# A change to a kernel

A Trainium2 kernel in Tile. Each change is traced through the code before it is run; then its result is given, and at the end why.

## The inputs

From the reference program:

~~~python
kernel_name = 'mk_adaln_ffn_d2_seqx_r4_058f0b'
~~~

The reference program's inputs, by name, type and shape:

~~~text
x: float32 [32, 64, 1024]
itok_B_0_7: int32 [32]
itok_B_78_3631: int32 [32]
L0_cond_W: float32 [1024, 1024]
L0_cond_Wr: float32 [8, 1024]
L0_cond_A: float32 [8, 16, 1024]
L0_cond_B: float32 [8, 1024, 16]
L0_ffn_Wq: float32 [64, 1024]
L0_ffn_Wr: float32 [48, 64]
L0_ffn_aux_keys: float32 [256, 64]
L0_ffn_aux_values: float32 [256, 1024]
L0_ffn_Wvd: float32 [64, 1024]
L0_ffn_Wvu: float32 [1024, 64]
L0_ffn_Wu1: float32 [256, 1024]
L0_ffn_bu1: float32 [256]
L0_ffn_Wu2: float32 [1, 256]
L0_ffn_bu2: float32 [1]
L0_ffn_gate_w1: float32 []
L0_ffn_gate_bias: float32 []
L0_ffn_log_rel: float32 [256]
L1_cond_log_dt: float32 [64]
L1_cond_C: float32 [64, 64, 2]
L1_cond_log_A_real: float32 [64, 64]
L1_cond_A_imag: float32 [64, 64]
L1_cond_D: float32 [64]
L1_ffn_c1_w: float32 [16, 1024]
L1_ffn_c2_w: float32 [3584, 16]
L1_ffn_w1: float32 [3584, 1024]
L1_ffn_w2t: float32 [3584, 1024]
~~~

## The kernel

This version passes the check below.

~~~python
import dataclasses
import math
from contextlib import ExitStack
import numpy as np
import concourse.bass as bass
import concourse.tile as tile
from concourse import mybir
from concourse.bass import ds
from concourse._compat import with_exitstack
from concourse.masks import make_identity
F32 = mybir.dt.float32
F32R = mybir.dt.float32r
BF16 = mybir.dt.bfloat16
F16 = mybir.dt.float16
I32 = mybir.dt.int32
AF = mybir.ActivationFunctionType
ALU = mybir.AluOpType
AX = mybir.AxisListType
PE = mybir.EngineType.PE
PSUM = bass.MemoryType.PSUM
DRAM = bass.MemoryType.DRAM
P = 128
KT = 8
NCH = 4
CT = 512
NH = 64
NB = 32
KZ = 1152
KOFF = 127
RG = 4
NG = 7
BIG = 1.0e30
MARK = -3.0e38
MAGIC = 12582912.0
TWO_PI = 6.283185
INV2PI = 1.0 / (2.0 * math.pi)
def _bits12(v):
    m, e = math.frexp(v)
    return math.ldexp(round(m * 4096.0) / 4096.0, e)
C_H = _bits12(INV2PI)
C_M = _bits12(INV2PI - C_H)
C_L = INV2PI - C_H - C_M
LN2_H = 0.693359375
LN2_L = math.log(2.0) - LN2_H
@with_exitstack
def _program(ctx: ExitStack, tc: tile.TileContext, a: dict, out: bass.AP):
    nc = tc.nc
    V, S, G, T, D = nc.vector, nc.scalar, nc.gpsimd, nc.tensor, nc.sync
    def f(ap):
        return ap.bitcast(F32)
    const = ctx.enter_context(tc.tile_pool(name="const", bufs=1))
    ps = ctx.enter_context(tc.tile_pool(name="ps", bufs=2, space=PSUM))
    dram = ctx.enter_context(tc.tile_pool(name="dram", bufs=1, space=DRAM))
    def psum(tag, name, bufs=2):
        return ps.tile([P, CT], F32, tag=tag, name=name, bufs=bufs)
    def split(src, hi, lo, lo_eng):
        S.copy(hi, src)
        lo_eng.tensor_tensor(out=lo, in0=src, in1=f(hi), op=ALU.subtract)
    XC = dram.tile([NCH, P, 8, KT, NH], F32, name="XC")
    Y = dram.tile([NCH, KT, P, CT], F32, name="Y")
    KZS = dram.tile([NH, 2, KZ], F16, name="KZS")
    WTS = dram.tile([KT, P, 2, KT * P], F32, name="WTS")
    WVS = dram.tile([P, 2, KT * P], F32, name="WVS")
    W1S = dram.tile([28, P, 2, KT * P], F16, name="W1S")
    W2S = dram.tile([NG, KT, P, 2, RG * P], F16, name="W2S")
    C2S = dram.tile([NG, P, CT], F32, name="C2S")
    sh = ctx.enter_context(tc.tile_pool(name="sh", bufs=2))
    ident = const.tile([P, P], F32, name="ident")
    make_identity(nc, ident)
    identr = const.tile([P, P], F32R, name="identr")
    V.tensor_copy(identr, ident)
    lmask = const.tile([P, KT, NB], F32, name="lmask")
    perm = const.tile([1, NB], I32, name="perm")
    kc = const.tile([1, NCH], I32, name="kc")
    wn = const.tile([P, 57], F32, name="wn")
    xn = const.tile([P, 32], F32, name="xn")
    yn = const.tile([P, 16], F32, name="yn")
    up = const.tile([P, 8], F32, name="up")
    dn = const.tile([P, 8], F32, name="dn")
    fac = const.tile([P, NH], F32, name="fac")
    low = const.tile([P, 16, 64], F32, name="low")
    ga = const.tile([P, 16], F32, name="ga")
    zs = const.tile([P, 16], F32, name="zs")
    iK = const.tile([P, NH], F32, name="iK")
    ones = const.tile([P, P], F32, name="ones")
    V.memset(ones, 1.0)
    expo = const.tile([P, NH], I32, name="expo")
    G.iota(expo, pattern=[[0, NH]], base=0x7F800000, channel_multiplier=0)
    keep = const.tile([P, CT], BF16, name="keep")
    V.memset(keep, 1.0)
    V.memset(keep.rearrange("p (n s) -> p n s", s=64)[:, :, 0:1], 0.0)
    def t2k(tag, name, dt=F32, bufs=2):
        return sh.tile([P, CT], dt, tag=tag, name=name, bufs=bufs)
    def t1k(tag, name, bufs=2):
        return sh.tile([P, 256], F32, tag=tag, name=name, bufs=bufs)
    def ts(o, i, s1_, op0, s2_=None, op1=None):
        if op1 is None:
            V.tensor_scalar(out=o, in0=i, scalar1=s1_, scalar2=None, op0=op0)
        else:
            V.tensor_scalar(out=o, in0=i, scalar1=s1_, scalar2=s2_, op0=op0, op1=op1)
    def tt(o, x, y, op):
        V.tensor_tensor(out=o, in0=x, in1=y, op=op)
    def stt(o, x, s, y, op0, op1):
        V.scalar_tensor_tensor(out=o, in0=x, scalar=s, in1=y, op0=op0, op1=op1)
    def pow2(up, down, bound, n):
        ts(down, bound, 1.0e-30, ALU.max)
        e = down.bitcast(I32)
        tt(e, e, expo[:, :n], ALU.bitwise_and)
        ts(up.bitcast(I32), e, -1.0, ALU.mult, float((254 + 14) << 23), ALU.add)
        ts(e, e, float(14 << 23), ALU.subtract)
    def pmax(m, n, name):
        pt = psum("m", name)
        T.transpose(pt[0:n, 0:P], m, ident)
        mm = sh.tile([8, 1], F32, tag="mm", name="mm" + name)
        V.tensor_reduce(out=mm[0:n], in_=pt[0:n, 0:P], axis=AX.X, op=ALU.max)
        dg = sh.tile([8, 8], F32, tag="dg", name="dg" + name)
        ts(dg[0:n, 0:n], ident[0:n, 0:n], mm[0:n], ALU.mult)
        T.matmul(pt[:, P : P + n], ones[0:n, :], dg[0:n, 0:n], start=True, stop=True, skip_group_check=True)
        return pt[:, P : P + n]
    def root(o, i):
        S.activation(o, i, AF.Sqrt)
        ts(o, o, 1.02, ALU.mult)
    def w_stage(pool, shape, src, scr, tag, name, bufs, eng):
        st_ = pool.tile([P, 1088], F32, tag="stg", name="s" + name)
        n = math.prod(shape[2:])
        D.dma_start(st_[:, :n], src)
        w = pool.tile(shape, F32R, tag=tag, name=name, bufs=bufs)
        split(st_[:, :n], w[:, 0], w[:, 1], eng)
        if scr is not None:
            G.dma_start(scr, f(w))
        return w
    pa_ctx = ExitStack()
    ac = pa_ctx.enter_context(tc.tile_pool(name="ac", bufs=1))
    kp = pa_ctx.enter_context(tc.tile_pool(name="kp", bufs=1))
    aw = pa_ctx.enter_context(tc.tile_pool(name="aw", bufs=2))
    def load(pool, shape, src, name, tag=None, dt=F32, bufs=None):
        t = pool.tile(shape, dt, tag=tag or name, name=name, bufs=bufs)
        D.dma_start(t, src)
        return t
    def stage(shape, src, name):
        t = aw.tile([P, 1088], F32, tag="stg", name=name)
        n = math.prod(shape[1:])
        v = t[: shape[0], :n]
        if len(shape) == 3:
            v = v.rearrange("p (a b) -> p a b", b=shape[2])
        D.dma_start(v, src)
        return v
    awr = ac.tile([P, KT, 272], F32R, name="awr")
    uqh = ac.tile([P, KT, 322], F32R, name="uqh")
    uql = ac.tile([P, KT, 320], F32R, name="uql")
    bth = ac.tile([P, 1024], F32R, name="bth")
    btl = ac.tile([P, 1024], F32R, name="btl")
    xk = {}
    wk = {}
    lenc = load(ac, [NB, 1], a["lenc"], "lenc", dt=I32)
    lens = load(ac, [NB, NB], a["lens"], "lens", dt=I32)
    langs = load(ac, [NB, 1], a["langs"], "langs", dt=I32)
    sf = ac.tile([NB, 4], F32, name="sf")
    lcol, gcol, bcol, rank = (sf[:, i : i + 1] for i in range(4))
    V.tensor_copy(lcol, lenc)
    V.tensor_copy(gcol, langs)
    si = ac.tile([NB, NB + 1], I32, name="si")
    G.iota(si[:, 0:NB], pattern=[[1, NB]], base=0, channel_multiplier=0)
    G.iota(si[:, NB : NB + 1], pattern=[[0, 1]], base=0, channel_multiplier=1)
    V.tensor_copy(bcol, si[:, NB : NB + 1])
    io = ac.tile([NB, NB], F32, name="io")
    V.tensor_copy(io, si[:, 0:NB])
    lrow = ac.tile([NB, NB], F32, name="lrow")
    V.tensor_copy(lrow, lens)
    so = ac.tile([NB, NB], F32, name="so")
    ts(so, lrow, lcol, ALU.is_equal)
    stt(so, io, bcol, so, ALU.is_lt, ALU.mult)
    stt(so, lrow, lcol, so, ALU.is_gt, ALU.add)
    V.tensor_reduce(out=rank, in_=so, axis=AX.X, op=ALU.add)
    slot = ac.tile([NB, NB], F32, name="slot")
    ts(slot, io, rank, ALU.is_equal)
    psl = psum("m", "psl")
    sw = ac.tile([NB, 2, P], F32, name="sw")
    V.tensor_copy(sw[:, 0, :], bcol.to_broadcast([NB, P]))
    V.tensor_copy(sw[:, 1, :], lcol.to_broadcast([NB, P]))
    T.matmul(psl[:, 0:NB], sw[:, 0, :], slot, start=True, stop=True)
    T.matmul(psl[:, NB : 2 * NB], sw[:, 1, :], slot, start=True, stop=True, skip_group_check=True)
    V.tensor_copy(perm, psl[0:1, 0:NB])
    lensf = ac.tile([P, NB], F32, name="lensf")
    V.tensor_copy(lensf, psl[:, NB : 2 * NB])
    li = ac.tile([P, KT], I32, name="li")
    G.iota(li, pattern=[[P, KT]], base=0, channel_multiplier=0)
    lf = ac.tile([P, KT], F32, name="lf")
    V.tensor_copy(lf, li)
    kq_ = ac.tile([1, NCH, KT], F32, name="kq_")
    tt(kq_, lensf[0:1, 0:NB:8].unsqueeze(2).to_broadcast([1, NCH, KT]), lf[0:1, :].unsqueeze(1).to_broadcast([1, NCH, KT]), ALU.is_gt)
    kf = ac.tile([1, NCH], F32, name="kf")
    V.tensor_reduce(out=kf, in_=kq_, axis=AX.X, op=ALU.add)
    ts(kf, kf, -1.0, ALU.add, 0.0, ALU.max)
    V.tensor_copy(kc, kf)
    ei = ac.tile([NB, 8], F32, name="ei")
    ts(ei, io[:, 0:8], gcol, ALU.is_equal, 5.0, ALU.mult)
    lbias = ac.tile([P, 16, 8], F32, name="lbias")
    def prep_lang(c):
        pl = psum("m", f"plang{c}")
        for t in range(4):
            e = aw.tile([NB, 2, NH], F32, tag="le", name=f"le{c}_{t}")
            s0 = c * 8 + t * 2
            V.tensor_copy(e, slot[:, s0 : s0 + 2].unsqueeze(2).to_broadcast([NB, 2, NH]))
            T.matmul(pl[:, t * 8 : t * 8 + 8], e.rearrange("b s h -> b (s h)"), ei, start=True, stop=True, skip_group_check=True)
        V.tensor_copy(lbias[:, c * 4 : c * 4 + 4, :], pl[:, 0:32].rearrange("p (t e) -> p t e", e=8))
    def load_x(c, q):
        h = aw.tile([P, 2, CT], F32R, tag="xh", name=f"xh{c}_{q}", bufs=5)
        l = aw.tile([P, 2, CT], F32R, tag="xl", name=f"xl{c}_{q}", bufs=5)
        for s in range(0, 8, 2):
            t = t2k("xr", f"xs{c}_{q}_{s}", bufs=3).rearrange("p (s k h) -> p s k h", s=4, k=2)[:, 0:2]
            for j in range(2):
                D.dma_start(t[:, j], a["xb"][ds(bslot[c * 8 + s + j], 1), :, 2 * q : 2 * q + 2].rearrange("o p k h -> (o p) k h"))
            hs = slice(s * NH, (s + 2) * NH)
            split(t.rearrange("p s k h -> p k s h"), h[:, :, hs].rearrange("p k (s h) -> p k s h", h=NH), l[:, :, hs].rearrange("p k (s h) -> p k s h", h=NH), V)
        for k in range(2):
            xk[c, q * 2 + k] = (h[:, k, :], l[:, k, :])
    bslot = {}
    def load_slots(c):
        for s in range(8):
            bslot[c * 8 + s] = nc.sync.value_load(perm[0:1, c * 8 + s : c * 8 + s + 1], min_val=0, max_val=NB - 1)
    def load_w(c, o):
        if c == 0:
            wk[c, o] = w_stage(aw, [P, 2, KT * P], a["WT"][o], WTS[o], "wt", f"wt{c}_{o}", 2, V)
        else:
            wk[c, o] = aw.tile([P, 2, KT * P], F32R, tag="wt", name=f"wt{c}_{o}", bufs=2)
            D.dma_start(f(wk[c, o]), WTS[o])
    st = stage([P, KT, 136], a["AWr"], "awrs")
    split(st, awr[:, :, 0:136], awr[:, :, 136:272], V)
    load_slots(0)
    for q in range(4):
        load_x(0, q)
    load_w(0, 0)
    st = stage([P, 1024], a["Bt"], "bts")
    split(st, bth, btl, G)
    def prep_uq():
        V.tensor_copy(uqh[:, :, 320:322], ones[:, 0:16].rearrange("p (k t) -> p k t", t=2))
        for k0, k1 in ((0, 3), (3, 6), (6, 8)):
            st = stage([P, k1 - k0, 320], a["U1Q"][:, k0:k1, :], f"uqs{k0}")
            split(st, uqh[:, k0:k1, 0:320], uql[:, k0:k1, :], G)
    lrel = load(ac, [P, 256], a["lrel"], "lrel")
    bu1 = load(ac, [P, 256], a["bu1"], "bu1")
    wu2 = load(ac, [P, 256], a["Wu2"], "wu2")
    sc = load(ac, [P, 3], a["sc"], "sc")
    mkh = ac.tile([P, CT], F32R, name="mkh")
    mkl = ac.tile([P, CT], F32R, name="mkl")
    vvm = ac.tile([P, 2, 256], F32R, name="vvm")
    s1 = ac.tile([P, 16], F32, name="s1")
    s2 = ac.tile([P, 16], F32, name="s2")
    le = ac.tile([P, 16], F32, name="le")
    def prep_mask():
        lj = ac.tile([P, KT], I32, name="lj")
        G.iota(lj, pattern=[[P, KT]], base=0, channel_multiplier=1)
        lg_ = ac.tile([P, KT], F32, name="lg_")
        V.tensor_copy(lg_, lj)
        for i in range(KT):
            ts(lmask[:, i, :], lensf, lg_[:, i : i + 1], ALU.is_gt)
    def prep_memory():
        kw = stage([P, 432], a["kw"], "kw")
        keysT, wr2T, wr2d = kw[:, 0:256], kw[0:64, 256:304], kw[0:48, 304:432]
        mkt = aw.tile([P, 1088], F32, tag="stg", name="mkt")
        mkf, rkT = mkt[:, 0:CT], mkt[0:48, CT : CT + 256]
        pr = psum("m", "prk")
        T.matmul(pr[:48, :256], wr2T, keysT[:64, :], start=True, stop=True)
        S.copy(rkT, pr[:48, :256])
        pm = psum("m", "pmk")
        T.matmul(pm[:, :256], wr2d, rkT, start=True, stop=True)
        ts(mkf[:, :256], pm[:, :256], 1.0 / math.sqrt(48.0), ALU.mult)
        ts(mkf[:, 256:], keysT, 0.125, ALU.mult)
        split(mkf, mkh, mkl, V)
        pv = psum("m", "pvv")
        for k0, k1 in ((0, 3), (3, 6), (6, 8)):
            st = stage([P, k1 - k0, 320], a["avw"][:, k0:k1, :], f"avs{k0}")
            for k in range(k0, k1):
                for s in range(2):
                    T.matmul(pv[:, s * 256 : s * 256 + 64], st[:, k - k0, s * P : (s + 1) * P], st[:, k - k0, 256:320], start=k == 0 and s == 0, stop=k == KT - 1 and s == 1, skip_group_check=True)
        for s in range(2):
            src = pv[:, s * 256 : s * 256 + 64]
            S.copy(vvm[:, s, 0:64], src)
            tt(vvm[:, s, 64:128], src, f(vvm[:, s, 0:64]), ALU.subtract)
        V.tensor_copy(vvm[:, :, 128:256], f(vvm[:, :, 0:128]))
    def prep_pred():
        st = stage([P, KT * P], a["c1rep"], "c1s")
        V.tensor_reduce(out=wn[:, 56:57], in_=st, axis=AX.X, op=ALU.max, apply_absolute_value=True)
        for j in range(0, NG, 2):
            n = min(2, NG - j)
            st = stage([P, n, CT], a["c2st"][:, j : j + n, :], f"c2s{j}")
            for i in range(n):
                ct = t2k("xr", f"c2r{j + i}", F32R, 3)
                S.copy(ct, st[:, i])
                G.tensor_tensor(out=ct[64:128, :], in0=st[64:128, i], in1=f(ct[64:128, :]), op=ALU.subtract)
                D.dma_start(C2S[j + i], f(ct))
    def norms(j):
        st = stage([P, 1024], a["w1n"][j] if j < 28 else a["w2n"][j - 28], f"wn{j}")
        jk = aw.tile([P, 1024], BF16, tag="sq", name=f"junk{j}")
        S.activation(jk, st, AF.Square, accum_out=wn[:, j : j + 1])
    def w_scales():
        m3 = aw.tile([P, 3], F32, name="m3", bufs=1)
        for i in range(2):
            V.tensor_reduce(out=m3[:, i : i + 1], in_=wn[:, i * 28 : i * 28 + 28], axis=AX.X, op=ALU.max)
        V.tensor_copy(m3[:, 2:3], wn[:, 56:57])
        pm = pmax(m3, 3, "pwn")
        b3 = aw.tile([P, 3], F32, name="b3", bufs=1)
        root(b3[:, 0:2], pm[:, 0:2])
        V.tensor_copy(b3[:, 2:3], pm[:, 2:3])
        pow2(up[:, 0:3], dn[:, 0:3], b3, 3)
    _knum = [0]
    def kt(shape, tag, dt=F32, bufs=1):
        _knum[0] += 1
        return kp.tile(shape, dt, tag=tag, name=f"{tag}_{_knum[0]}", bufs=bufs)
    def rnd(o, i):
        ts(o, i, MAGIC, ALU.add)
        ts(o, o, MAGIC, ALU.subtract)
    def expm1_parts(x, n):
        q, r, p_ = (kt([P, 2 * NH], f"e_{i}")[:, :n] for i in "qrp")
        si = kt([P, 2 * NH], "e_i", I32)[:, :n]
        em = kt([P, 2 * NH], "e_em")[:, :n]
        ex = kt([P, 2 * NH], "e_ex", bufs=2)[:, :n]
        ts(q, x, -87.0, ALU.max, 88.0, ALU.min)
        ts(r, q, 1.0 / math.log(2.0), ALU.mult)
        rnd(p_, r)
        stt(r, p_, -LN2_H, q, ALU.mult, ALU.add)
        stt(r, p_, -LN2_L, r, ALU.mult, ALU.add)
        ts(q, p_, 127.0, ALU.add, 8388608.0, ALU.mult)
        V.tensor_copy(si, q)
        s = si.bitcast(F32)
        cs = [1.0 / math.factorial(i) for i in range(1, 10)]
        ts(p_, r, cs[8], ALU.mult, cs[7], ALU.add)
        for i in range(6, -1, -1):
            tt(p_, p_, r, ALU.mult)
            ts(p_, p_, cs[i], ALU.add)
        tt(p_, p_, r, ALU.mult)
        tt(p_, p_, s, ALU.mult)
        ts(q, s, -1.0, ALU.add)
        tt(em, p_, q, ALU.add)
        tt(ex, p_, s, ALU.add)
        return em, ex
    def wrap(o, i):
        r = kt(list(i.shape), f"wr{i.shape[-1]}_{len(i.shape)}")
        rnd(r, i)
        tt(o, i, r, ALU.subtract)
    dre = fh = fl = al_ = be_ = offs = qf = pf = kd = dpd = None
    def prep_k():
        nonlocal dre, fh, fl, al_, be_, offs, qf, pf, kd, dpd
        half = slice(0, 64), slice(64, 128)
        ldt = load(kp, [P, NH], a["ldt"], "ldt")
        lar = load(kp, [P, NH], a["lAr"], "lar")
        aim = load(kp, [P, NH], a["Aim"], "aim")
        c0t = load(kp, [P, NH], a["C0"], "c0t")
        c1t = load(kp, [P, NH], a["C1"], "c1t")
        dpd = load(kp, [P, 16], a["Dp"], "dpd")
        lg = kt([P, 2 * NH], "lg")
        V.tensor_copy(lg[:, :NH], ldt)
        V.tensor_copy(lg[:, NH:], lar)
        _, ex = expm1_parts(lg, 2 * NH)
        dt = kt([P, NH], "dt")
        V.tensor_copy(dt, ex[:, :NH])
        are = kt([P, NH], "are")
        ts(are, ex[:, NH:], -1.0, ALU.mult)
        dre = kt([P, NH], "dre")
        tt(dre, are, dt, ALU.mult)
        dim_ = kt([P, NH], "dim")
        tt(dim_, aim, dt, ALU.mult)
        em, ex = expm1_parts(dre, NH)
        ah = kt([P, NH], "ah", F32R)
        V.tensor_copy(ah, dim_)
        al = kt([P, NH], "al")
        tt(al, dim_, f(ah), ALU.subtract)
        fh = kt([P, NH], "fh")
        fl = kt([P, NH], "fl")
        t0 = kt([P, NH], "t0")
        t1 = kt([P, NH], "t1")
        ts(t0, f(ah), C_H, ALU.mult)
        rnd(t1, t0)
        tt(t0, t0, t1, ALU.subtract)
        ts(t1, t0, 4096.0, ALU.mult)
        rnd(t1, t1)
        ts(fh, t1, 1.0 / 4096.0, ALU.mult)
        tt(fl, t0, fh, ALU.subtract)
        ts(t0, al, C_H, ALU.mult)
        rnd(t1, t0)
        tt(t0, t0, t1, ALU.subtract)
        ts(t1, f(ah), C_M, ALU.mult)
        tt(t0, t0, t1, ALU.add)
        ts(t1, f(ah), C_L, ALU.mult)
        stt(t1, al, C_M, t1, ALU.mult, ALU.add)
        tt(t0, t0, t1, ALU.add)
        tt(fl, fl, t0, ALU.add)
        th = kt([P, NH], "th")
        tt(th, fh, fl, ALU.add)
        wrap(th, th)
        sn = kt([P, NH], "sn")
        S.activation(sn, th, AF.Sin, scale=TWO_PI)
        sh = kt([P, NH], "sh")
        S.activation(sh, th, AF.Sin, scale=TWO_PI / 2)
        nr = kt([P, NH], "nr")
        ni = kt([P, NH], "ni")
        tt(sh, sh, sh, ALU.mult)
        ts(t0, sh, -2.0, ALU.mult, 1.0, ALU.add)
        tt(nr, em, t0, ALU.mult)
        stt(nr, sh, -2.0, nr, ALU.mult, ALU.add)
        tt(ni, ex, sn, ALU.mult)
        br = kt([P, NH], "br")
        bi = kt([P, NH], "bi")
        tt(t0, nr, are, ALU.mult)
        tt(t1, ni, aim, ALU.mult)
        tt(br, t0, t1, ALU.add)
        tt(t0, ni, are, ALU.mult)
        tt(t1, nr, aim, ALU.mult)
        tt(bi, t0, t1, ALU.subtract)
        tt(t0, are, are, ALU.mult)
        tt(t1, aim, aim, ALU.mult)
        tt(t0, t0, t1, ALU.add)
        V.reciprocal(t0, t0)
        ts(t0, t0, 2.0, ALU.mult)
        tt(br, br, t0, ALU.mult)
        tt(bi, bi, t0, ALU.mult)
        ctr = kt([P, NH], "ctr")
        cti = kt([P, NH], "cti")
        tt(t0, br, c0t, ALU.mult)
        tt(t1, bi, c1t, ALU.mult)
        tt(ctr, t0, t1, ALU.subtract)
        tt(t0, br, c1t, ALU.mult)
        tt(t1, bi, c0t, ALU.mult)
        tt(cti, t0, t1, ALU.add)
        stt(t0, ctr, -1.0, ctr, ALU.mult, ALU.max)
        stt(t1, cti, -1.0, cti, ALU.mult, ALU.max)
        tt(t0, t0, t1, ALU.add)
        pb_ = psum("m", "pbound")
        T.matmul(pb_[:, :NH], ones, t0, start=True, stop=True)
        drep = load(kp, [P, NH], a["Drep"], "drep")
        stt(t1, drep, -1.0, drep, ALU.mult, ALU.max)
        tt(t1, t1, pb_[:, :NH], ALU.add)
        sK = kt([P, NH], "sK")
        pow2(sK, iK, t1, NH)
        for j in range(4):
            js = slice(j * 32, (j + 1) * 32)
            tt(dpd[js, :], dpd[js, :], sK[js, j::4], ALU.mult)
        tt(ctr, ctr, sK, ALU.mult)
        tt(cti, cti, sK, ALU.mult)
        al_ = kt([P, NH], "alpha")
        be_ = kt([P, NH], "beta")
        V.tensor_copy(al_[half[0], :], ctr[half[0], :])
        ts(al_[half[1], :], cti[half[1], :], -1.0, ALU.mult)
        ts(be_[half[0], :], cti[half[0], :], -1.0, ALU.mult)
        ts(be_[half[1], :], ctr[half[1], :], -1.0, ALU.mult)
        offs = kt([P, 1], "offs")
        V.memset(offs[half[0], :], 0.25)
        V.memset(offs[half[1], :], 0.0)
        qi = kt([P, 32], "qi", I32)
        G.iota(qi, pattern=[[1, 32]], base=0, channel_multiplier=0)
        qf = kt([P, 32], "qf")
        V.tensor_copy(qf, qi)
        pf = kt([P, 32], "pf")
        ts(pf, qf, 32.0, ALU.mult)
        zero = kt([NH, 2, KOFF + 1], "zero", F16)
        V.memset(zero, 0.0)
        D.dma_start(KZS[:, :, 0:KOFF], zero[:, :, 0:KOFF])
        kd = kt([P, 16, 32], "kd")
    HB = 4
    def ktables(hb):
        hs = slice(hb * HB, (hb + 1) * HB)
        sh3 = [P, HB, 32]
        def bh(t):
            return t[:, hs].unsqueeze(2).to_broadcast(sh3)
        def bq(t):
            return t.unsqueeze(1).to_broadcast(sh3)
        def angle(o, idx):
            x = kt(sh3, "x1")
            tt(x, bh(fh), bq(idx), ALU.mult)
            wrap(x, x)
            tt(o, bh(fl), bq(idx), ALU.mult)
            tt(o, o, x, ALU.add)
        zq = kt(sh3, "zq", bufs=2)
        tr = kt(sh3, "tr", bufs=2)
        an = kt(sh3, "an")
        de = kt(sh3, "de", bufs=2)
        angle(an, qf)
        ts(an, an, offs, ALU.add)
        wrap(an, an)
        S.activation(zq, an, AF.Sin, scale=TWO_PI)
        tt(de, bh(dre), bq(qf), ALU.mult)
        S.activation(de, de, AF.Exp)
        tt(zq, zq, de, ALU.mult)
        an2 = kt(sh3, "an")
        angle(an2, pf)
        wrap(an2, an2)
        S.activation(tr, an2, AF.Sin, scale=TWO_PI)
        co = kt(sh3, "co", bufs=2)
        ts(an2, an2, 0.25, ALU.add)
        wrap(an2, an2)
        S.activation(co, an2, AF.Sin, scale=TWO_PI)
        tt(co, co, bh(al_), ALU.mult)
        tt(tr, tr, bh(be_), ALU.mult)
        tt(tr, tr, co, ALU.add)
        de2 = kt(sh3, "de", bufs=2)
        tt(de2, bh(dre), bq(pf), ALU.mult)
        S.activation(de2, de2, AF.Exp)
        tt(tr, tr, de2, ALU.mult)
        return tr, zq
    def kblocks(hb, tr, zq):
        for g2 in range(HB // 4):
            g = hb * (HB // 4) + g2
            pk = psum("m", f"pk{g}")
            T.matmul(
                pk[:, :P],
                tr[:, g2 * 4 : g2 * 4 + 4, :].rearrange("p h q -> p (h q)"),
                zq[:, g2 * 4 : g2 * 4 + 4, :].rearrange("p h q -> p (h q)"),
                start=True,
                stop=True,
            )
            for j in range(4):
                V.tensor_copy(kd[j * 32 : (j + 1) * 32, g, :], pk[j * 32 : (j + 1) * 32, j * 32 : (j + 1) * 32])
    def kstore():
        tt(kd[:, :, 0], kd[:, :, 0], dpd, ALU.add)
        khl = kt([P, 2, 16, 32], "khl", F16)
        S.copy(khl[:, 0], kd)
        tt(khl[:, 1], kd, khl[:, 0], ALU.subtract)
        for j in range(4):
            for i in range(2):
                d3 = bass.AP(tensor=KZS.tensor, offset=KZS.offset + j * 2 * KZ + i * KZ + KOFF, ap=[[32, 32], [8 * KZ, 16], [1, 32]])
                D.dma_start(d3, khl[j * 32 : (j + 1) * 32, i])
    tm = {}
    def gates(c):
        hg = []
        for t in range(4):
            pg = psum("m", f"pg{c}_{t}")
            for k in range(KT):
                for i in range(2):
                    T.matmul(pg[:, :272], xk[c, k][i][:, t * P : (t + 1) * P], awr[:, k, :], start=k == 0 and i == 0, stop=k == KT - 1 and i == 1)
            s = aw.tile([P, 136], F32, tag="gs", name=f"gs{c}_{t}")
            S.copy(s, pg[:, 136:272])
            tt(s, s, pg[:, 0:136], ALU.add)
            lgt = aw.tile([P, 8], F32, tag="lgt", name=f"lgt{c}_{t}")
            tt(lgt, s[:, 128:136], lbias[:, c * 4 + t, :], ALU.add)
            mx = aw.tile([P, 8], F32, tag="mx", name=f"mx{c}_{t}")
            V.max(mx, lgt)
            m1 = aw.tile([P, 1], F32, tag="m1", name=f"m1{c}_{t}")
            ts(m1, mx[:, 0:1], -1.0, ALU.mult)
            V.memset(mx[:, 2:8], MARK)
            rp = aw.tile([P, 8], F32, tag="rp", name=f"rp{c}_{t}")
            V.match_replace(rp, mx, lgt, MARK)
            ee = aw.tile([P, 8], F32, tag="ee", name=f"ee{c}_{t}")
            S.activation(ee, lgt, AF.Exp, bias=m1, scale=1.0)
            tt(rp, rp, lgt, ALU.not_equal)
            tt(ee, ee, rp, ALU.mult)
            V.tensor_reduce(out=m1, in_=ee, axis=AX.X, op=ALU.add)
            V.reciprocal(m1, m1)
            ts(ee, ee, m1, ALU.mult, 2.0, ALU.mult)
            h = aw.tile([P, 8, 16], F32, tag="hg", name=f"hg{c}_{t}", bufs=4)
            tt(h, s[:, 0:128].rearrange("p (e r) -> p e r", r=16), ee.unsqueeze(2).to_broadcast([P, 8, 16]), ALU.mult)
            hg.append(h)
        return hg
    def hgT(c, hg):
        pt = psum("m", f"phg{c}")
        for t in range(4):
            T.transpose(pt[:, t * P : (t + 1) * P], hg[t].rearrange("p e r -> p (e r)"), ident)
        hh = aw.tile([P, CT], F32R, tag="hgh", name=f"hgh{c}", bufs=1)
        hl = aw.tile([P, CT], F32R, tag="hgl", name=f"hgl{c}", bufs=1)
        split(pt, hh, hl, V)
        return hh, hl
    def base_w(c, o):
        pb = psum("b", f"pb{c}_{o}")
        w = wk[c, o]
        first = True
        for k in range(KT):
            xh, xl = xk[c, k]
            T.matmul(pb, w[:, 0, k * P : (k + 1) * P], xh, start=first, stop=False)
            first = False
            T.matmul(pb, w[:, 0, k * P : (k + 1) * P], xl, start=False, stop=False)
            T.matmul(pb, w[:, 1, k * P : (k + 1) * P], xh, start=False, stop=False)
        return pb
    def base_lora(c, o, pb, hgt, acc):
        os_ = slice(o * P, (o + 1) * P)
        hh, hl = hgt
        T.matmul(pb, bth[:, os_], hh, start=False, stop=False)
        T.matmul(pb, bth[:, os_], hl, start=False, stop=False)
        T.matmul(pb, btl[:, os_], hh, start=False, stop=True)
        ch = aw.tile([P, CT], F32R, tag="ch", name=f"ch{c}_{o}", bufs=3)
        cl = aw.tile([P, CT], F32R, tag="cl", name=f"cl{c}_{o}", bufs=3)
        split(pb, ch, cl, V)
        sq = acc if o == 0 else aw.tile([P, CT], F32, tag="sq", name=f"sq{c}_{o}")
        S.activation(sq, pb, AF.Square)
        if o:
            G.tensor_tensor(out=acc, in0=acc, in1=sq, op=ALU.add)
        xc = t2k("hf", f"xc{c}_{o}")
        xh, xl = xk[c, o]
        tt(xc, pb, f(xh), ALU.add)
        G.tensor_tensor(out=xc, in0=xc, in1=f(xl), op=ALU.add)
        G.dma_start(XC[c, :, :, o, :], xc.rearrange("p (s h) -> p s h", h=NH))
        return ch, cl
    def tokm(c, o, chl, pts):
        ch, cl = chl
        for t in range(4):
            tsl = slice(t * P, (t + 1) * P)
            T.matmul(pts[t][:, :322], ch[:, tsl], uqh[:, o, :], start=o == 0, stop=False)
            T.matmul(pts[t][:, :320], ch[:, tsl], uql[:, o, :], start=False, stop=False)
            T.matmul(pts[t][:, :322], cl[:, tsl], uqh[:, o, :], start=False, stop=o == KT - 1)
    def evac_tokm(c, pts, acc):
        st = {"q": t2k("rst", f"q{c}", F32R)}
        for t in range(4):
            i = c * 4 + t
            pt = pts[t]
            q = st["q"][:, t * P : (t + 1) * P]
            split(pt[:, 256:320], q[:, 0:64], q[:, 64:128], V)
            V.tensor_copy(s1[:, i : i + 1], pt[:, 320:321])
            u = t1k("sa", f"u{i}")
            tt(u, pt[:, 0:256], bu1, ALU.add)
            S.activation(u, u, AF.Gelu_apprx_tanh)
            tt(u, u, wu2, ALU.mult)
            V.tensor_reduce(out=le[:, i : i + 1], in_=u, axis=AX.X, op=ALU.add)
        st["acc"] = acc
        return st
    def sumsq(c, st):
        p2 = psum("m", f"p2{c}")
        for t in range(4):
            T.matmul(p2[:, 2 * t : 2 * t + 2], st["acc"][:, t * P : (t + 1) * P], ones[:, 0:2], start=True, stop=True)
        V.tensor_copy(s2[:, c * 4 : c * 4 + 4], p2[:, 0:8:2])
    def qT(c, st):
        pq = psum("m", f"pq{c}")
        for t in range(4):
            T.transpose(pq[:, t * P : (t + 1) * P].bitcast(F32R), st["q"][:, t * P : (t + 1) * P], identr)
        qt = t2k("c2", f"qt{c}", F32R)
        S.copy(qt, pq)
        st["qt"] = qt
    def scores(c, st, t):
        i = c * 4 + t
        pp = psum("m", f"pp{i}")
        T.matmul(pp, st["qt"][:, t * P : (t + 1) * P], mkh, start=True, stop=False)
        T.matmul(pp, st["qt"][:, t * P : (t + 1) * P], mkl, start=False, stop=True)
        rs = t1k("eq", f"rs{i}")
        at = t1k("cn", f"at{i}")
        tt(rs, pp[:, 0:256], lrel, ALU.add)
        tt(at, pp[:, 256:512], lrel, ALU.add)
        mx = sh.tile([P, 8], F32, tag="bmx", name=f"mxs{i}")
        V.max(mx, rs)
        rp = t1k("mk", f"rps{i}", 3)
        V.match_replace(rp, mx, rs, MARK)
        tt(rp, rp, rs, ALU.not_equal)
        tt(at, at, rp, ALU.mult)
        ts(rp, rp, -1.0, ALU.add, BIG, ALU.mult)
        tt(at, at, rp, ALU.add)
        m1 = sh.tile([P, 1], F32, tag="m1", name=f"m1s{i}")
        V.tensor_reduce(out=m1, in_=at, axis=AX.X, op=ALU.max)
        ts(m1, m1, -1.0, ALU.mult)
        ew = t1k("sb", f"ew{i}")
        S.activation(ew, at, AF.Exp, bias=m1, scale=1.0, accum_out=zs[:, i : i + 1])
        st.setdefault("ew", {})[t] = ew
    def lowmm(c, st, t):
        i = c * 4 + t
        pe = psum("m", f"pe{i}")
        for s in range(2):
            T.transpose(pe[:, s * P : (s + 1) * P], st["ew"][t][:, s * P : (s + 1) * P], ident)
        ehl = t2k("hf", f"ehl{i}", F32R)
        eh, el = ehl[:, 0:256], ehl[:, 256:512]
        split(pe[:, :256], eh, el, V)
        pl = psum("m", f"pl{i}")
        n = 0
        for s in range(2):
            for e in (eh, el):
                T.matmul(pl[:, :256], e[:, s * P : (s + 1) * P], vvm[:, s, :], start=n == 0, stop=n == 3)
                n += 1
        t_ = sh.tile([P, 64], F32, tag="lt", name=f"lt{i}")
        S.copy(t_, pl[:, 64:128])
        tt(low[:, i, :], t_, pl[:, 0:64], ALU.add)
    def gate_all():
        def g16(name):
            return aw.tile([P, 16], F32, tag=name, name=name, bufs=1)
        mean = g16("mean")
        var = g16("var")
        ts(mean, s1, 1.0 / 1024.0, ALU.mult)
        tt(mean, mean, mean, ALU.mult)
        stt(var, s2, 1.0 / 1024.0, mean, ALU.mult, ALU.subtract)
        ts(var, var, 0.0, ALU.max)
        lv = g16("lv")
        S.activation(lv, var, AF.Ln, bias=1.0, scale=1.0)
        tot = aw.tile([P, 1], F32, name="tot", bufs=1)
        V.tensor_reduce(out=tot, in_=lv, axis=AX.X, op=ALU.add)
        sg = g16("sg")
        S.activation(sg, le, AF.Sigmoid, bias=sc[:, 0:1], scale=1.0)
        pm_ = psum("m", "ptot")
        T.matmul(pm_[:, 0:1], ones, tot, start=True, stop=True)
        ts(tot, pm_[:, 0:1], 1.0 / 2048.0, ALU.mult, 1.0e-6, ALU.add)
        V.reciprocal(tot, tot)
        ts(lv, lv, tot, ALU.mult, 0.5, ALU.mult)
        u = g16("uu")
        stt(u, sg, 2.5, lv, ALU.mult, ALU.add)
        ts(u, u, 0.0, ALU.max, 5.0, ALU.min)
        ts(u, u, 0.5, ALU.subtract, 1.0 / 1.5, ALU.mult)
        ts(u, u, 0.0, ALU.max, 1.0, ALU.min)
        ts(u, u, sc[:, 1:2], ALU.mult, sc[:, 2:3], ALU.add)
        S.activation(ga, u, AF.Sigmoid)
        stt(ga, ga, 0.05, ga, ALU.is_ge, ALU.mult)
    prev = None
    kq = []
    for c in range(NCH):
        prep_lang(c)
        hg = gates(c)
        if c == 0:
            load_w(0, 1)
            prep_uq()
        pts = [psum(f"t{t}", f"pt{c}_{t}", 1) for t in range(4)]
        acc = aw.tile([P, CT], F32, tag="acc", name=f"acc{c}", bufs=1)
        pb = {}
        chl = {}
        for o in range(KT):
            pb[o] = base_w(c, o)
            if o >= 1 and o + 1 < KT:
                load_w(c, o + 1)
            if o == 0 and prev:
                sumsq(c - 1, prev)
                qT(c - 1, prev)
            if o == 1:
                hgt = hgT(c, hg)
                chl[0] = base_lora(c, 0, pb[0], hgt, acc)
            if o >= 1:
                chl[o] = base_lora(c, o, pb[o], hgt, acc)
                tokm(c, o - 1, chl[o - 1], pts)
            if prev and 1 <= o <= 4:
                scores(c - 1, prev, o - 1)
            if prev and 3 <= o <= 6:
                lowmm(c - 1, prev, o - 3)
            if c == 0:
                if o == 2:
                    prep_memory()
                elif o == 4:
                    prep_k()
                elif o == 5:
                    prep_mask()
                elif o == 6:
                    prep_pred()
            else:
                hb = (c - 1) * 8 + o
                if hb < 16:
                    kq.append((hb, *ktables(hb)))
                if kq and (len(kq) > 1 or hb >= 16):
                    kblocks(*kq.pop(0))
                for j in range(7):
                    n = (hb * 56) // 24
                    if n + j < ((hb + 1) * 56) // 24:
                        norms(n + j)
            if c + 1 < NCH and o == 6:
                load_slots(c + 1)
                load_x(c + 1, 0)
            if c + 1 < NCH and o == 7:
                for q in range(1, 4):
                    load_x(c + 1, q)
                load_w(c + 1, 0)
        if c + 1 < NCH:
            load_w(c + 1, 1)
        tokm(c, 7, chl[7], pts)
        prev = evac_tokm(c, pts, acc)
        if c == 3:
            kstore()
    w_stage(aw, [P, 2, KT * P], a["WvuT"], WVS, "wt", "wv", 2, V)
    sumsq(NCH - 1, prev)
    gate_all()
    w_scales()
    qT(NCH - 1, prev)
    for t in range(4):
        scores(NCH - 1, prev, t)
        if t:
            lowmm(NCH - 1, prev, t - 1)
    lowmm(NCH - 1, prev, 3)
    pa_ctx.close()
    dc = ctx.enter_context(tc.tile_pool(name="dc", bufs=1))
    dw = ctx.enter_context(tc.tile_pool(name="dw", bufs=2))
    x1 = dc.tile([P, NB, KT, NH], F32, name="x1")
    c1 = dc.tile([P, 2, KT * P], F16, name="c1")
    toe = {}
    cv_ctx = ExitStack()
    cv = cv_ctx.enter_context(tc.tile_pool(name="cv", bufs=3))
    def ytile(name, shape, dt):
        return dw.tile(shape, dt, tag="y", name=name)
    for c in range(NCH):
        D.dma_start(x1[:, c * 8 : (c + 1) * 8], XC[c])
    wv = ytile("wv", [P, 2, KT * P], F32R)
    D.dma_start(f(wv), WVS)
    def residual(c):
        gz = sh.tile([P, 4], F32, tag="gz", name=f"gz{c}")
        tsl = slice(c * 4, (c + 1) * 4)
        V.reciprocal(gz, zs[:, tsl])
        tt(gz, gz, ga[:, tsl], ALU.mult)
        lg = t1k("sa", f"lg{c}").rearrange("p (t v) -> p t v", v=64)
        tt(lg, low[:, tsl, :], gz.unsqueeze(2).to_broadcast([P, 4, 64]), ALU.mult)
        lr = t2k("rst", f"lr{c}", F32R).rearrange("p (t v) -> p t v", v=P)
        split(lg, lr[:, :, 0:64], lr[:, :, 64:128], V)
        pq = psum("m", f"plo{c}")
        for t in range(4):
            T.transpose(pq[:, t * P : (t + 1) * P].bitcast(F32R), lr[:, t, :], identr)
        lt = t2k("c2", f"lowT{c}", F32R)
        S.copy(lt, pq)
        for o in range(KT):
            os_ = slice(o * P, (o + 1) * P)
            pd = psum("b", f"pd{c}_{o}")
            T.matmul(pd, wv[:, 0, os_], lt, start=True, stop=False)
            T.matmul(pd, wv[:, 1, os_], lt, start=False, stop=True)
            xv = x1[:, c * 8 : (c + 1) * 8, o, :]
            tt(xv, xv, pd.rearrange("p (s h) -> p s h", h=NH), ALU.add)
            jk = sh.tile([P, 8, NH], BF16, tag="eq", name=f"jx{c}_{o}")
            S.activation(jk, xv, AF.Square, accum_out=xn[:, c * 8 + o : c * 8 + o + 1])
    def x_scale():
        m1 = sh.tile([P, 1], F32, tag="m1", name="mxn")
        V.tensor_reduce(out=m1, in_=xn, axis=AX.X, op=ALU.max)
        pm = pmax(m1, 1, "pxn")
        b1 = sh.tile([P, 1], F32, tag="m1", name="bxn")
        root(b1, pm)
        pow2(up[:, 3:4], dn[:, 3:4], b1, 1)
        ts(fac, iK, dn[:, 3:4], ALU.mult)
    def load_toe(h):
        t_ = cv.tile([P, 2, 1024], F16, tag="toe", name=f"toe{h}")
        D.dma_start(t_, bass.AP(tensor=KZS.tensor, offset=KZS.offset + h * 2 * KZ, ap=[[1, P], [KZ, 2], [1, 1024]]))
        toe[h] = t_
    def conv(q):
        yb = ytile(f"yb{q}", [P, KT, NCH, P], F32)
        for hh in range(16):
            h = q * 16 + hh
            for n in range(h, min(h + 3, NH)):
                if n not in toe:
                    load_toe(n)
            t_ = toe[h]
            u_ = cv.tile([P, 2, KT, NB], F16, tag="u", name=f"u{h}")
            src = x1[:, :, :, h].rearrange("p s i -> p i s")
            S.activation(u_[:, 0], src, AF.Copy, scale=up[:, 3:4])
            stt(u_[:, 1], src, up[:, 3:4], u_[:, 0], ALU.mult, ALU.subtract)
            pc = psum(f"t{h % 2}", f"pc{h}", 1)
            p3 = pc[:, :256].rearrange("p (i b) -> p i b", b=NB)
            for d in range(8):
                ds_ = slice(d * P, (d + 1) * P)
                for w, i in ((0, 0), (0, 1), (1, 0)):
                    T.matmul(p3[:, d:8, :], t_[:, w, ds_], u_[:, i, 0 : 8 - d, :], start=d == 0 and w == 0 and i == 0, stop=d == 7 and w == 1, skip_group_check=True)
            stt(
                yb[:, :, :, hh * 8 : hh * 8 + 8].rearrange("p i c s -> p (i c) s"),
                pc[:, :256].rearrange("p (n s) -> p n s", s=8),
                fac[:, h : h + 1],
                lmask.rearrange("p i (c s) -> p (i c) s", s=8),
                ALU.mult,
                ALU.mult,
            )
            if hh % 4 == 3:
                V.tensor_reduce(out=yn[:, q * 4 + hh // 4 : q * 4 + hh // 4 + 1], in_=yb[:, :, :, (hh - 3) * 8 : hh * 8 + 8].rearrange("p i c s -> p (i c) s"), axis=AX.XY, op=ALU.max, apply_absolute_value=True)
        for c in range(NCH):
            G.dma_start(Y[c, :, :, q * P : (q + 1) * P].rearrange("k p t -> p k t"), yb[:, :, c, :])
    def y_scale():
        m1 = sh.tile([P, 1], F32, tag="m1", name="myn")
        V.tensor_reduce(out=m1, in_=yn, axis=AX.X, op=ALU.max)
        pm = pmax(m1, 1, "pyn")
        pow2(up[:, 4:5], dn[:, 4:5], pm, 1)
        ts(dn[:, 5:6], dn[:, 0:1], dn[:, 1:2], ALU.mult)
        ts(dn[:, 5:6], dn[:, 5:6], dn[:, 4:5], ALU.mult, 2.0**20, ALU.mult)
    yt = {}
    def load_y(c):
        y_ = ytile(f"y{c}", [P, 2, KT, CT], F16)
        for k in range(KT):
            st = t2k("xr", f"ys{c}_{k}", bufs=3)
            D.dma_start(st, Y[c, k])
            S.activation(y_[:, 0, k], st, AF.Copy, scale=up[:, 4:5])
            stt(y_[:, 1, k], st, up[:, 4:5], y_[:, 0, k], ALU.mult, ALU.subtract)
        yt[c] = y_
    def rstack(c):
        pr_ = psum("m", f"pr{c}")
        n = 0
        for k in range(KT):
            for w, i in ((0, 0), (0, 1), (1, 0)):
                T.matmul(pr_, c1[:, w, k * P : (k + 1) * P], yt[c][:, i, k], start=n == 0, stop=n == 23)
                n += 1
        s = t2k("rst", f"rst{c}", F32R)
        S.copy(s, pr_)
        for q in (1, 3):
            qs = slice(q * 32, (q + 1) * 32)
            tt(s[qs, :], pr_[qs, :], f(s[qs, :]), ALU.subtract)
        return s
    for h in range(3):
        load_toe(h)
    for c in range(NCH):
        residual(c)
    x_scale()
    for q in range(4):
        conv(q)
    cv_ctx.close()
    y_scale()
    load_y(0)
    dd = ctx.enter_context(tc.tile_pool(name="dd", bufs=2))
    mT = {}
    c2t = {}
    def inter(c, g, s, t_=range(4)):
        for t in t_:
            if t == 0:
                c2t[c, g] = t2k("c2", f"c2_{c}_{g}", F32R)
                D.dma_start(f(c2t[c, g]), C2S[g])
                mT[c, g] = dd.tile([P, RG, CT], BF16, tag="mT", name=f"mT{c}_{g}", bufs=3)
            c2, m = c2t[c, g], mT[c, g]
            pi = psum("m", f"pi{c}_{g}_{t}")
            T.matmul(pi, s[:, t * P : (t + 1) * P], c2, start=True, stop=True)
            p3 = pi.rearrange("p (n s) -> p n s", s=64)
            mx = sh.tile([P, 8], F32, tag="bmx", name=f"bmx{c}_{g}_{t}")
            V.tensor_reduce(out=mx, in_=p3, axis=AX.X, op=ALU.max)
            eq = sh.tile([P, CT], BF16, tag="eq", name=f"eq{c}_{g}_{t}")
            V.tensor_tensor(out=eq.rearrange("p (n s) -> p n s", s=64), in0=p3, in1=mx.unsqueeze(2).to_broadcast([P, 8, 64]), op=ALU.is_equal)
            cn = sh.tile([P, CT], BF16, tag="cn", name=f"cn{c}_{g}_{t}")
            V.tensor_tensor_scan(out=cn, data0=keep, data1=eq, initial=0.0, op0=ALU.mult, op1=ALU.add)
            mk = sh.tile([P, CT], BF16, tag="mk", name=f"mk{c}_{g}_{t}", bufs=3)
            stt(mk, cn, 1.0, eq, ALU.is_equal, ALU.mult)
            D.dma_start_transpose(m[:, :, t * P : (t + 1) * P], mk)
    ht = {}
    def w16(c, shape, src, scr, sc_, tag, name, bufs):
        w = dd.tile(shape, F16, tag=tag, name=name, bufs=bufs)
        if c:
            D.dma_start(w, scr)
            return w
        st_ = dd.tile(shape[:1] + shape[2:], F32, tag="stg", name="s" + name)
        D.dma_start(st_, src)
        S.activation(w[:, 0], st_, AF.Copy, scale=sc_)
        stt(w[:, 1], st_, sc_, w[:, 0], ALU.mult, ALU.subtract)
        G.dma_start(scr, w)
        return w
    kreg = {}
    def d1(c, g, r):
        rt = g * RG + r
        w = w16(c, [P, 2, KT * P], a["w1s"][rt], W1S[rt], up[:, 0:1], "w1", f"w1_{c}_{rt}", 4)
        pg = psum("b", f"pG{c}_{rt}")
        y_ = yt[c]
        def mm(k, j, **kw):
            w_, i = ((0, 0), (0, 1), (1, 0))[j]
            T.matmul(pg, w[:, w_, k * P : (k + 1) * P], y_[:, i, k], **kw)
        if c not in kreg:
            kreg[c] = nc.tensor.value_load(kc[0:1, c : c + 1], min_val=0, max_val=KT - 1)
        mm(0, 0, start=True, stop=False)
        mm(0, 1, start=False, stop=False)
        for arm in tc.Switch({PE: kreg[c]}, KT):
            for k in range(1, arm + 1):
                for j in range(3):
                    mm(k, j, start=False, stop=False)
        mm(0, 2, start=False, stop=True)
        hg_ = t2k("hg", f"hg{c}_{rt}")
        S.activation(hg_, pg, AF.Relu, scale=2.0**-20)
        hf = t2k("hf", f"hf{c}_{rt}")
        tt(hf, hg_, mT[c, g][:, r, :], ALU.mult)
        h_ = dd.tile([P, 2, CT], F16, tag="h", name=f"h{c}_{rt}", bufs=8)
        S.copy(h_[:, 0], hf)
        G.tensor_tensor(out=h_[:, 1], in0=hf, in1=h_[:, 0], op=ALU.subtract)
        ht[c, rt] = h_
    def d2(c, g, o):
        w = w16(c, [P, 2, RG * P], a["w2s"][g, o], W2S[g, o], up[:, 1:2], "w2", f"w2_{c}_{g}_{o}", 6)
        po = psum(f"t{2 + o % 2}", f"po{c}_{g}_{o}", 1)
        n = 0
        for r in range(RG):
            h_ = ht[c, g * RG + r]
            rs = slice(r * P, (r + 1) * P)
            for w_, i in ((0, 0), (0, 1), (1, 0)):
                T.matmul(po, w[:, w_, rs], h_[:, i, :], start=n == 0, stop=n == 3 * RG - 1)
                n += 1
        x3 = x1[:, c * 8 : (c + 1) * 8, o, :].rearrange("p s h -> p h s")
        stt(x3, po.rearrange("p (h s) -> p h s", s=8), dn[:, 5:6], x3, ALU.mult, ALU.add)
    def store(c, o0, o1):
        for s in range(8):
            n = c * 8 + s
            dst = out[ds(bslot[n], 1), :, o0:o1].rearrange("b p i h -> (b p) i h")
            D.dma_start(dataclasses.replace(dst, dep_tracking_offset=(n * P * KT + o0) * NH), x1[:, n, o0:o1])
    sc1 = dd.tile([P, KT * P], F32, tag="stg", name="sc1")
    D.dma_start(sc1, a["c1rep"])
    S.activation(c1[:, 0], sc1, AF.Copy, scale=up[:, 2:3])
    stt(c1[:, 1], sc1, up[:, 2:3], c1[:, 0], ALU.mult, ALU.subtract)
    rs_ = {0: rstack(0)}
    inter(0, 0, rs_[0])
    inter(0, 1, rs_[0])
    for n in range(NCH * NG + 1):
        c, g = divmod(n, NG)
        ci, gi = divmod(n + 2, NG)
        cp, gp = divmod(n - 1, NG)
        for r in range(RG):
            if n < NCH * NG:
                d1(c, g, r)
            if ci < NCH:
                inter(ci, gi, rs_[ci], range(r, r + 1))
            if n:
                d2(cp, gp, 2 * r)
                d2(cp, gp, 2 * r + 1)
            if n and gp == NG - 1 and r == 1 and cp == NCH - 1:
                store(cp, 0, 4)
        if n and gp == NG - 1:
            store(cp, 4 if cp == NCH - 1 else 0, 8)
        if c + 1 < NCH:
            if g == 3:
                load_y(c + 1)
            if g == 4:
                rs_[c + 1] = rstack(c + 1)
def _layout(i):
    def rep(v, n=P):
        return np.repeat(np.asarray(v).reshape(1, -1), n, axis=0)
    rev = np.arange(1024).reshape(8, P)[:, ::-1].reshape(-1)
    d = {}
    d["xb"] = i["x"].transpose(0, 2, 1)[:, rev].reshape(NB, KT, P, NH).transpose(0, 2, 1, 3)
    d["AWr"] = np.concatenate([i["L0_cond_A"].reshape(P, 1024), i["L0_cond_Wr"]], 0)[:, rev].T.reshape(8, P, 136).transpose(1, 0, 2)
    d["WT"] = i["L0_cond_W"][rev][:, rev].reshape(8, P, 8, P).transpose(0, 3, 2, 1).reshape(8, P, 1024)
    d["Bt"] = i["L0_cond_B"].transpose(0, 2, 1).reshape(P, 1024)[:, rev]
    d["langs"] = i["itok_B_0_7"].reshape(NB, 1)
    d["lenc"] = i["itok_B_78_3631"].reshape(NB, 1)
    d["lens"] = rep(i["itok_B_78_3631"], NB)
    d["w1n"] = i["L1_ffn_w1"].reshape(28, P, 1024)
    d["w2n"] = i["L1_ffn_w2t"].reshape(28, P, 1024)
    d["U1Q"] = np.concatenate([i["L0_ffn_Wu1"], i["L0_ffn_Wq"]], 0)[:, rev].T.reshape(8, P, 320).transpose(1, 0, 2)
    kw = np.zeros((P, 432), np.float32)
    kw[:, :256] = np.concatenate([i["L0_ffn_aux_keys"].T] * 2, 0)
    kw[:64, 256:304] = i["L0_ffn_Wr"].T
    kw[:48, 304:] = np.concatenate([i["L0_ffn_Wr"]] * 2, 1)
    d["kw"] = kw
    d["avw"] = np.concatenate([i["L0_ffn_aux_values"], i["L0_ffn_Wvd"]], 0).T.reshape(8, P, 320).transpose(1, 0, 2)
    d["WvuT"] = np.concatenate([i["L0_ffn_Wvu"][rev].T] * 2, 0)
    d["lrel"] = rep(i["L0_ffn_log_rel"])
    d["bu1"] = rep(i["L0_ffn_bu1"])
    d["Wu2"] = rep(i["L0_ffn_Wu2"])
    d["sc"] = rep(np.stack([i["L0_ffn_bu2"].reshape(()), i["L0_ffn_gate_w1"].reshape(()), i["L0_ffn_gate_bias"].reshape(())]))
    d["ldt"] = rep(i["L1_cond_log_dt"])
    for n, m in (("lAr", "log_A_real"), ("Aim", "A_imag")):
        d[n] = np.concatenate([i["L1_cond_" + m].T] * 2, 0)
    for n, j in (("C0", 0), ("C1", 1)):
        d[n] = np.concatenate([i["L1_cond_C"][:, :, j].T] * 2, 0)
    dp = np.zeros((4, 32, 16), np.float32)
    dp[:, 0, :] = i["L1_cond_D"].reshape(16, 4).T
    d["Dp"] = dp.reshape(P, 16)
    d["Drep"] = rep(i["L1_cond_D"])
    c1 = np.zeros((1024, 4, 32), np.float32)
    c1[:, :, :16] = i["L1_ffn_c1_w"].T[:, None, :]
    d["c1rep"] = c1.reshape(8, P, P).transpose(1, 0, 2).reshape(P, KT * P)
    c2 = np.zeros((4, 32, 3584), np.float32)
    c2[:, :16, :] = i["L1_ffn_c2_w"].T[None]
    d["c2st"] = c2.reshape(P, NG, CT)
    d["w1s"] = i["L1_ffn_w1"].reshape(28, P, 8, P).transpose(0, 3, 2, 1).reshape(28, P, 1024)
    d["w2s"] = i["L1_ffn_w2t"][:, rev].reshape(NG, RG, P, 8, P).transpose(0, 3, 2, 1, 4).reshape(NG, 8, P, RG * P)
    return {n: np.ascontiguousarray(v) for n, v in d.items()}, rev
def kernel(**inputs):
    import concourse.bacc as bacc
    from concourse.bass_utils import run_bass_kernel_spmd
    arrays, rev = _layout({n: np.asarray(v) for n, v in inputs.items()})
    nc = bacc.Bacc("TRN2", target_bir_lowering=False, num_devices=1)
    aps = {n: nc.dram_tensor(n, v.shape, mybir.dt.from_np(v.dtype), kind="ExternalInput").ap() for n, v in arrays.items()}
    out = nc.dram_tensor("out_0_dram", (NB, P, KT, NH), F32, kind="ExternalOutput").ap()
    with tile.TileContext(nc) as tc:
        _program(tc, aps, out)
    r = run_bass_kernel_spmd(nc, [arrays], core_ids=[0])
    o = np.asarray(r.results[0]["out_0_dram"])
    inv = np.argsort(rev)
    o = o.transpose(0, 3, 2, 1).reshape(NB, NH, 1024)
    return np.ascontiguousarray(o[:, :, inv])
~~~

## The check

Each version is built for the chip and then run in the instruction-level simulator with its race detector on. The run must end, and the outputs must be finite and agree with the reference within bounds. A version can fail by a data race, a semaphore race, a deadlock, NaN or inf, wrong values, a read of memory that it has not written, or a refusal by the build. The simulator fills memory that was never written with NaN and refuses most reads of bytes that still belong to an earlier tile. Tile gives a tile its slot at its first write; tiles of one tag take their slots in the order in which the code first writes them, while other ready work may be reordered; a deadlock over slots is found when the kernel is built. The race detector takes semaphore waits and drains, with what follows from them, as order. Queue order serves between TensorE's matmuls and transposes, except in the row-tile case below; on another engine it does not order a compute instruction's write after an earlier compute instruction's read, whatever the distance. It also counts as data races, when nothing orders them, two engines on one PSUM bank and 32-partition quadrant, reads included; two matmuls from different row tiles of one tiling mode into one bank and quadrant; and two Pool instructions in which different Q7 cores both read or both write the same 16 partitions, the cores being counted from each operand's start partition. A wait on an engine's compute instruction covers its earlier compute instructions. Most reads of SBUF or PSUM bytes last written under another tensor's name are refused, padding included.

## Change 1, to the kernel above

~~~diff
--- before.py
+++ after.py
@@ -694,7 +694,8 @@
     prev = None
     kq = []
     for c in range(NCH):
-        prep_lang(c)
+        if c == 0:
+            prep_lang(0)
         hg = gates(c)
         if c == 0:
             load_w(0, 1)
@@ -723,6 +724,9 @@
             if c == 0:
                 if o == 2:
                     prep_memory()
+                elif o == 3:
+                    for n in range(1, NCH):
+                        prep_lang(n)
                 elif o == 4:
                     prep_k()
                 elif o == 5:
@@ -934,6 +938,9 @@
         mm(0, 2, start=False, stop=True)
         hg_ = t2k("hg", f"hg{c}_{rt}")
         S.activation(hg_, pg, AF.Relu, scale=2.0**-20)
+        return hg_
+    def mask(c, g, r, hg_):
+        rt = g * RG + r
         hf = t2k("hf", f"hf{c}_{rt}")
         tt(hf, hg_, mT[c, g][:, r, :], ALU.mult)
         h_ = dd.tile([P, 2, CT], F16, tag="h", name=f"h{c}_{rt}", bufs=8)
@@ -942,7 +949,7 @@
         ht[c, rt] = h_
     def d2(c, g, o):
         w = w16(c, [P, 2, RG * P], a["w2s"][g, o], W2S[g, o], up[:, 1:2], "w2", f"w2_{c}_{g}_{o}", 6)
-        po = psum(f"t{2 + o % 2}", f"po{c}_{g}_{o}", 1)
+        po = psum(f"t{o % 4}", f"po{c}_{g}_{o}", 1)
         n = 0
         for r in range(RG):
             h_ = ht[c, g * RG + r]
@@ -962,15 +969,20 @@
     S.activation(c1[:, 0], sc1, AF.Copy, scale=up[:, 2:3])
     stt(c1[:, 1], sc1, up[:, 2:3], c1[:, 0], ALU.mult, ALU.subtract)
     rs_ = {0: rstack(0)}
-    inter(0, 0, rs_[0])
-    inter(0, 1, rs_[0])
     for n in range(NCH * NG + 1):
         c, g = divmod(n, NG)
         ci, gi = divmod(n + 2, NG)
         cp, gp = divmod(n - 1, NG)
         for r in range(RG):
             if n < NCH * NG:
-                d1(c, g, r)
+                if n == 0 and r:
+                    inter(0, 1, rs_[0], ((), (0,), (1, 2), (3,))[r])
+                if n == 0 and r == 0:
+                    inter(0, 0, rs_[0], (0, 1))
+                hg_ = d1(c, g, r)
+                if n == 0 and r == 0:
+                    inter(0, 0, rs_[0], (2, 3))
+                mask(c, g, r, hg_)
             if ci < NCH:
                 inter(ci, gi, rs_[ci], range(r, r + 1))
             if n:
~~~

### Trace

1. Hunks in order.
 - (a) The per-chunk `prep_lang(c)` becomes `if c == 0: prep_lang(0)`. It touches tag "le" (2 slots in `aw`), PSUM tag "m" (2 banks) and slices of `lbias`.
 - (b) `prep_lang(1..3)` moves to c=0, o=3.
 - (c) `d1` now ends with `return hg_`, and a new `mask(c, g, r, hg_)` holds the hf/h part (tags "hg", "hf", "h", "mT").
 - (d) `po` moves from tags t2/t3 to `t{o % 4}`, one bank each.
 - (e) The two opening `inter` calls move inside n=0, in pieces. They touch tags "c2", "mT", "bmx", "eq", "cn", "mk" and "m".

2. Hunks a and b, data. `gates(c)` reads `lbias[:, c * 4 + t, :]`, which is rows 0..3 for c=0.
 - `prep_lang(0)` runs before `gates(0)` and writes `lbias[:, 0:4, :]`.
 - At c=0, o=3 the calls n=1,2,3 write rows 4..7, 8..11 and 12..15. `gates(1)` comes after the whole c=0 loop, so every row is written before it is read.
 - The inputs `slot` and `ei` sit in `ac`, which has bufs=1 and closes only at `pa_ctx.close()`.
 - Writer and reader of `lbias` are both VectorE, and Tile places the semaphore between them. Rows 4..15 do not overlap the rows read by `gates(0)`.

3. Hunks a and b, slots and PSUM. Does the burst of three `pl` tiles block "m"?
 - Each `pl` takes one bank, receives four matmuls and is freed by the `V.tensor_copy(lbias...)`.
 - At o=3 of c=0 the neighbours on "m" are `phg0` (o=1), the three tiles of `prep_memory` (o=2) and `pbound` (o=4).
 - None of the earlier ones waits on something that waits on one of these three `pl` tiles, and no `pl` waits on `pbound`. With prev None there is no `scores` or `lowmm`. The tag drains in code order.
 - "le": twelve tiles pass through two slots, each freed by its own matmul.

4. Are the K=32 matmuls safe in that bank?
 - All four start at partition 0 of `e` and `ei`, so they share one row tile. They write columns 0:8, 8:16, 16:24 and 24:32.
 - Each has start=True, which by the Trainium skill's PSUM page clears bits and not data. Nothing accumulates there, so the earlier columns keep their values.
 - The previous tile in the bank was evacuated by an engine whose read the slot's release waits for. The next user waits on the VectorE copy, which waited on these matmuls. Bank use is ordered on both sides.

5. The name `n` in `for n in range(1, NCH)` belongs to `_program`. The later use `n = (hb * 56) // 24` assigns it anew, and the nested functions that use n assign their own. No leak.

6. Hunk c. Names: `rt` is still set in `d1` for `w16` and `pg`, and is set again in `mask`. `hg_` is passed as an argument.
 - `ht[c, rt] = h_` is still the end of the moved part, so `d2` finds its entries.
 - `mask` follows its `d1` at once except at n=0, r=0, where `inter(0, 0, ..., (2, 3))` stands between.
 - "hg" has two slots, and `hg0_0` is held alone there. `inter` does not use "hg" or "hf". The first-write order of "hg", "hf" and "h" is unchanged.

7. Hunk e, n=0 by hand. (ci, gi) = divmod(2, 7) = (0, 2).
 - r=0: inter(0,0,(0,1)), d1(0,0,0), inter(0,0,(2,3)), mask(0,0,0), inter(0,2,{0}).
 - r=1: inter(0,1,(0,)), d1, mask, inter(0,2,{1}).
 - r=2: inter(0,1,(1,2)), d1, mask, inter(0,2,{2}).
 - r=3: inter(0,1,(3,)), d1, mask, inter(0,2,{3}).
 
 Does `mask(0,0,0)` read all of mT0_0? It reads `mT[c, g][:, r, :]`, all 512 columns; the transposes of t=0..3 wrote columns 0..511 in the statements before it. The dict entries for (0,1) are made at r=1 with t=0, before t=1,2,3 use them. At n=1, mask(0,1,0) finds mT0_1 complete since r=3 of n=0.

8. The first-write order on "c2" is now 0_0, 0_2, 0_1. Can two slots carry that?
 - c2_0_0 is last read by inter(0,0,3), which precedes inter(0,2,0) in the code and does not depend on it. c2_0_2 takes the other slot and c2_0_1 takes the slot of c2_0_0.
 - Both end at r=3 of n=0. The next tile, c2_0_3, comes at n=1, r=0, after both. The earlier tenants (`qt`, `lowT`) ended with their scores and residual. No cycle.

9. "mT" has three slots, and the order is 0_0, 0_2, 0_1, 0_3, 0_4.
 - mT0_3 (n=1, r=0) needs mT0_0 free. Its last read is mask(0,0,3) at n=0, so that is met.
 - mT0_4 (n=2, r=0) is the delicate one: mT0_2 is still being read in n=2. mT0_1, last read by mask(0,1,3) at n=1, has been released, and slots come from a free pool.
 - If the slots went strictly in turn, mT0_4 would have to wait for mask(0,2,3). Would that close a cycle? That mask needs hg from d1(0,2,3), the finished mT0_2, and "h" slots freed by d2 of earlier groups. None of these needs mT0_4.
 - Its transposes would be held with up to three "mk" tiles, and "eq" and "cn" would back up behind them, while the "m" banks are still emptied by the `eq` compare. Delay only, under either rule.
 - From n=3 on, the order is 0_5, 0_6, ... as in code, with at most three live tiles.

10. The transposes stay on `D`, the one transposing stream in this phase; `G.dma_start` is a plain copy. The Trainium skill's corruption rule concerns two streams, so it is not triggered.

11. Hunk d. Banks: "m" 2 + "b" 2 + t0..t3 = 8, unchanged.
 - t0 and t1 were last held by `pc` of `conv`, read by the `stt` into `yb`; `po` on t0 gets the slot after that release.
 - `po` is written over its full 128×512 with `start=n == 0`, so all 2 KiB are new under its own name before `stt(x3, po...)` reads it.
 - With o=0..7 each tag serves two tiles per group, each freed by its `stt`. t2 and t3 simply serve fewer tiles. Two live tiles never share a bank, so the reader of one and the matmuls of another cannot collide.

12. The tail: at n=28 no `d1` or `mask` runs, ci=4 skips `inter`, and d2(3,6,*) runs with `store` as before. x1 column o is updated once per group, still in code order.

13. Weighing. No hunk adds SBUF or changes arithmetic, operand types or engines. The riskiest new access is the `mT` rotation with 0_2 written before 0_1. It is closed by `mask(c, g, r, hg_)` at n=1 ending the use of mT0_1 before `inter(0, 4, ...)` at n=2, and by mask(0,2,3) needing nothing of mT0_4. A build deadlock from an unseen slot rule is the residual doubt. The forecast is a pass.

Verdict before the run: it passes the check (chance of passing: 88 in 100).

### Result

The version passed the check.

## Why change 1 passed

A near version read memory that it had not written, or went out of bounds:

~~~text
RuntimeError: Attempt to read data for sbuf tensor mT0_0_7854 (id: 1232) accessed memory that's potentially conflicting with
  - toe61_7610 (line 815, id: 1209)
~~~

From that version to this one:

~~~diff
--- before.py
+++ after.py
@@ -939,4 +939,7 @@
         hg_ = t2k("hg", f"hg{c}_{rt}")
         S.activation(hg_, pg, AF.Relu, scale=2.0**-20)
+        return hg_
+    def mask(c, g, r, hg_):
+        rt = g * RG + r
         hf = t2k("hf", f"hf{c}_{rt}")
         tt(hf, hg_, mT[c, g][:, r, :], ALU.mult)
@@ -972,8 +975,13 @@
         cp, gp = divmod(n - 1, NG)
         for r in range(RG):
-            if n == 0:
-                inter(0, r // 2, rs_[0], range(2 * r % 4, 2 * r % 4 + 2))
             if n < NCH * NG:
-                d1(c, g, r)
+                if n == 0 and r:
+                    inter(0, 1, rs_[0], ((), (0,), (1, 2), (3,))[r])
+                if n == 0 and r == 0:
+                    inter(0, 0, rs_[0], (0, 1))
+                hg_ = d1(c, g, r)
+                if n == 0 and r == 0:
+                    inter(0, 0, rs_[0], (2, 3))
+                mask(c, g, r, hg_)
             if ci < NCH:
                 inter(ci, gi, rs_[ci], range(r, r + 1))
~~~

The easiest place to break is the first read of `mT[0, 0]`. `tt(hf, hg_, mT[c, g][:, r, :], ALU.mult)` reads all 512 columns of row r, while each `inter` step t writes only columns `t * P : (t + 1) * P` (of all four rows). All four steps must therefore stand in the code before the first mask.

In this version `inter(0, 0, rs_[0], (0, 1))` and `inter(0, 0, rs_[0], (2, 3))` both precede `mask(c, g, r, hg_)` at n=0, r=0. `mT0_1` gets steps 0, then 1 and 2, then 3 before n=1 reads it.

The near version issued `range(2 * r % 4, 2 * r % 4 + 2)`: at r=0 only t=0 and 1, then `d1`, which still held the multiply. Columns 256 to 511 were written at r=1, too late. The message fits: a read of `mT0_0` met bytes of `toe61`, a tile of the closed `cv` pool. It names no reading instruction, but the multiply is the only instruction in the code that reads `mT`, and only that of `d1` at r=0 stands ahead of steps 2 and 3.

The rule, from code and message, is that a read traced ahead of its writer gets no order after it. Before change 1, `inter(0, 0, rs_[0])` ran whole ahead of the loop.

On a chip. No chip run of this version is shown, and a pass in the simulator leaves that open.

The trace in hindsight. The forecast was right. Step 7 decided it: it asked whether `mask(0,0,0)` reads all of `mT0_0` and closed this on the four transposes traced before it. Step 13 ranked the `mT` rotation as riskier, but the near run shows the column coverage was the sharper edge.



Step 9's fallback with slots taken strictly in turn rests on a guess about the slot rule and was not run in that form. The pass settles the doubt left in step 13: the build finds no slot deadlock with `mT0_2` first written before `mT0_1`.

To carry over. When a producer that fills a tile in column pieces is spread over loop trips, list which pieces stand in the code before the first consumer, and compare them with the full range that consumer reads.
